# A change to a kernel

A Trainium2 kernel in raw Bass. Each change is traced through the code before it is run; then its result is given, and at the end why.

## The inputs

From the reference program:

~~~python
kernel_name = 'mk_sandwich_d1_jaxref_r8_0ef9d7'
~~~

The reference program's inputs, by name, type and shape:

~~~text
L0_attn_x: float32 [4, 1024, 128]
L0_attn_Wq: float32 [128, 128]
L0_attn_bq: float32 [128]
L0_attn_Wk: float32 [128, 32]
L0_attn_bk: float32 [32]
L0_attn_Wv: float32 [128, 32]
L0_attn_bv: float32 [32]
L0_attn_ln_g: float32 [128]
L0_attn_ln_b: float32 [128]
L0_attn_Wo: float32 [128, 128]
L0_attn_bo: float32 [128]
L0_ffn_Wq: float32 [128, 128]
L0_ffn_bq: float32 [128]
L0_ffn_Wk: float32 [128, 128]
L0_ffn_bk: float32 [128]
L0_ffn_Wv: float32 [128, 128]
L0_ffn_bv: float32 [128]
L0_ffn_Wo: float32 [128, 128]
L0_ffn_bo: float32 [128]
L0_ffn_gW: float32 [128, 8]
L0_ffn_gb: float32 [8]
L0_ffn_W1: float32 [8, 128, 256]
L0_ffn_b1: float32 [8, 256]
L0_ffn_W2: float32 [8, 256, 128]
L0_ffn_b2: float32 [8, 128]
L0_ffn_ln1_g: float32 [128]
L0_ffn_ln1_b: float32 [128]
L0_ffn_ln2_g: float32 [128]
L0_ffn_ln2_b: float32 [128]
~~~

## The kernel

This version passes the check below. Parts that the changes do not touch are left out, as marked.

~~~python
import concourse.bass as bass
from concourse import mybir
from contextlib import ExitStack
FP32 = mybir.dt.float32
BF16 = mybir.dt.bfloat16
ALU = mybir.AluOpType
ACT = mybir.ActivationFunctionType
AX = mybir.AxisListType
B, N, D = 4, 1024, 128
P = 128
H, HD = 16, 8
KVH = 4
E, FF = 8, 256
NT = N // P
HG = 4
UNITS = B * H // HG
UPB = H // HG
CH = 512
NC = N // CH
QPARTS = [0, 0, 0, 1, 1, 2]
KPARTS = [0, 1, 2, 0, 1, 0]
NB = len(QPARTS)
ROWS = NB * HD
MROWS = 3
VW = HG * (HD + 1)
VPAD = 60
SCALE = float(HD) ** -0.5
EPS = 1e-5
NEG = -1e30
LEAD = 4
RING = 3
PRING = 4
TSLOT = 4
def wait(eng, sem, value):
    if isinstance(value, int) and value <= 0:
        return
    eng.wait_ge(sem, value)
class Plan:
    def __init__(self, causal):
        self.causal = causal
        self.steps = [(c, kt) for c in range(NC) for kt in range(NT)
                      if not causal or kt * P < (c + 1) * CH]
        self.n = len(self.steps)
        self.rows = []
        for qt in range(NT):
            for half in range(NC):
                width = min(CH, (qt + 1) * P - half * CH) if causal else CH
                if width > 0:
                    self.rows += [(qt, half, width, g, r) for g in range(2) for r in range(2)]
        self.nr = len(self.rows)
        self.per = self.nr // self.n
        assert self.per == 4 and self.nr == 4 * self.n
        self.used_slots = self.nr + 1
        self.slots = -(-self.used_slots // RING) * RING
    def off(self, c, kt):
        return max(0, kt * P - c * CH) if self.causal else 0
    def first(self, c, kt):
# ... lines 58 to 89 left out
def sandwich(nc, x_d, wq1, bq1, wk1, bk1, wv1, bv1, lng1, lnb1, wo1, bo1,
# ... lines 91 to 93 left out
    def sb(name, shape, dt=FP32):
        return ctx.enter_context(nc.sbuf_tensor(name, shape, dt))
    def dram(name, shape, dt):
        return nc.dram_tensor(name, shape, dt, kind="Internal").ap()
    def sem(name):
        return ctx.enter_context(nc.semaphore(name))
    with ctx:
        q_st = [dram(f"q_st{a}", (UNITS, HG, NB, HD, N), BF16) for a in range(2)]
        k_st = [dram(f"k_st{a}", (UNITS, HG, NB, HD, N), BF16) for a in range(2)]
        v_st = [dram(f"v_st{a}", (UNITS, N, VW), FP32) for a in range(2)]
        o_st = [dram(f"o_st{a}", (UNITS, HG, HD + 1, N), FP32) for a in range(2)]
        wq_s = [sb(f"wq{a}", [P, D]) for a in range(2)]
        wk_s = [sb(f"wk{a}", [P, D]) for a in range(2)]
        wv_s = [sb(f"wv{a}", [P, D]) for a in range(2)]
        wo_s = [sb(f"wo{a}", [P, D]) for a in range(2)]
        bq_s = [sb(f"bq{a}", [P, 1]) for a in range(2)]
        bk_s = [sb(f"bk{a}", [P, 1]) for a in range(2)]
        bv_s = [sb(f"bv{a}", [P, D]) for a in range(2)]
        bo_s = [sb(f"bo{a}", [P, D]) for a in range(2)]
        lng_s, lnb_s = sb("lng", [P, 1]), sb("lnb", [P, 1])
# ... lines 114 to 121 left out
        mask_k = sb("mask_k", [P, P], BF16)
        before_e = sb("before_e", [P, E, E])
        X = sb("X", [P, B, NT * D])
        XH = sb("XH", [P, B, NT * D])
# ... lines 126 to 137 stand in the diff
        res, div = sb("res", [P, NT * D]), sb("div", [P, NT * D])
        QS = [sb(f"QS{p}", [P, 2, N], BF16) for p in range(2)]
        KS = [[sb(f"KS{p}{h}", [P, 2, N], BF16) for h in range(2)] for p in range(2)]
        QR = [[sb(f"QR{p}{h}", [P, 2, N], BF16) for h in range(2)] for p in range(2)]
        KR = [sb(f"KR{p}", [P, 2, N], BF16) for p in range(2)]
        VS = [sb(f"VS{p}", [P, NT, VPAD]) for p in range(2)]
        PR = [sb(f"PR{p}", [P, HG, CH]) for p in range(PRING)]
        OS = [sb(f"OS{c}", [P, CH]) for c in range(NC)]
        mx = [sb(f"mx{p}", [P, NT, 4, 2]) for p in range(2)]
        nm, nm2 = sb("nm", [P, NT * 4]), sb("nm2", [P, NT * 4])
# ... lines 148 to 153 stand in the diff
        acc = [flat(PR[0], k) for k in range(2)]
        hT = [PR[1][:, 2 * k:2 * k + 2, :] for k in range(2)]
        cmp1, cmp2 = (PR[2][:, k, :].rearrange("p (t e f) -> p t e f", t=NT, e=E) for k in range(2))
# ... lines 157 to 160 left out
        PS = ctx.enter_context(nc.psum_tensor("PS", [P, 8, CH], FP32))
        TB = 0
        AC = 4
        RB = 5
        x_loaded = [sem("x_first_loaded"), sem("x_rest_loaded")]
        weights_loaded = [sem(f"weights{a}_loaded") for a in range(2)]
        const_ready = sem("const_ready")
        const_dve = sem("const_dve")
        cleared, CLEARED = sem("cleared"), 4
# ... lines 170 to 189 left out
                     ((l1g_s, l1g), (l1b_s, l1b), (l2g_s, l2g), (l2b_s, l2b))]
        LOADED = [16 * len(part) for part in loads]
        def signals(phase, names):
# ... lines 193 to 200 stand in the diff
        tail = signals("tail", TAIL)
        ATT = ("row_ready row_read chain max_ready scores_a scores_b exp_a exp_b pv_done "
               "acc_copied")
        att = [signals(f"att{a}", ATT) for a in range(2)]
        for a in range(2):
            for name, n in (("row_loaded", 2), ("main_loaded", 2), ("maxrow_loaded", 2), ("o_stored", NC)):
                att[a][name] = [sem(f"att{a}_{name}{p}") for p in range(n)]
        plans = [Plan(True), Plan(False)]
        class Chain:
            def __init__(self, eng, counts, base):
                self.eng, self.counts, self.base, self.n = eng, counts, base, 0
            def link(self, ins):
# ... lines 213 to 244 stand in the diff
            return lambda t: PS[:, bank + t // 4, (t % 4) * D:(t % 4 + 1) * D]
        def wide(v):
            return v[:, :].rearrange("p (a d) -> p a d", a=1).to_broadcast([P, NT, D])
        def banks(bank):
            return PS[:, bank:bank + 2, :].rearrange("p c (t d) -> p (c t) d", d=D)
        def tiles(buf):
# ... lines 251 to 260 stand in the diff
        def transpose_tiles(bank, src):
            for t in range(NT):
                ins = nc.tensor.transpose(PS[:, bank + t // 4, (t % 4) * P:(t % 4 + 1) * P],
                                          src[:, t * P:(t + 1) * P], ident[:, :])
            return ins
        def transpose_outputs(o_banks, l_bank):
            transpose_tiles(o_banks, oT)
            for t in range(NT):
                ins = nc.tensor.transpose(PS[:, l_bank, t * H:(t + 1) * H], lT[:, t * P:(t + 1) * P],
                                          ident[0:H, 0:H])
            return ins
        def load_outputs(sp, signal, a, b):
# ... lines 273 to 464 stand in the diff
                for p in range(2):
                    body(2 * i + p, p, i)
            with eng.Fori(1, UNITS // 2 - 1) as i:
# ... lines 468 to 474 left out
        def att_pe(pe, a):
            S, pl = att[a], plans[a]
            def row_scores(v, vp, vi, r):
# ... lines 478 to 481 left out
                wait(pe, S["row_read"], pl.before(v, x))
                bank = RB + x % RING
# ... lines 484 to 491 left out
            def transpose_maxima(v, vp, stream):
                pe.wait_ge(S["max_ready"], v + 1)
                wait(pe, S["row_read"], pl.before(stream, TSLOT))
                bank = PS[:, RB + TSLOT % RING, :].bitcast(BF16)
# ... lines 496 to 500 left out
            def scores(u, p, i, s, g):
                c, kt = pl.steps[s]
                off = pl.off(c, kt)
                done, signal = (S["exp_a"], S["scores_a"]) if g == 0 else (S["exp_b"], S["scores_b"])
# ... lines 505 to 533 left out
            def body(u, p, i):
                for s in range(pl.n):
                    more = pl.stream(u, s)
                    nxt = (u, p, i, s + 1) if s + 1 < pl.n else (*ahead(u, p, i, 1), 0)
                    run_next = not (isinstance(nxt[0], int) and nxt[0] == UNITS)
                    old = (u, p, s - 1) if s else (u - 1, 1 - p, pl.n - 1)
                    run_old = not (isinstance(old[0], int) and old[0] < 0)
                    def maxima(count):
                        for _ in range(count):
                            while more:
                                v, r = more.pop(0)
                                if r is None:
                                    transpose_maxima(v, (p + 1) % 2, v + 1)
                                else:
                                    d = 1 if s + LEAD < pl.n else 2
                                    _, vp, vi = ahead(u, p, i, d)
                                    row_scores(v, vp, vi, r)
                                    break
                    anew = pl.steps[old[2]][1] == 0
                    if run_next:
                        scores(*nxt, 0)
                    maxima(1)
                    if run_old and not anew:
                        values(*old, 0)
                    maxima(1)
                    if run_next:
                        scores(*nxt, 1)
                    maxima(1)
                    if run_old and not anew:
                        values(*old, 1)
                    maxima(1)
                    if run_old and anew:
                        values(*old, 0)
                        values(*old, 1)
# ... lines 568 to 579 left out
        def att_dve(dve, a):
# ... lines 581 to 590 left out
            def parts_of_max(v, vp):
# ... lines 592 to 601 left out
                ins = nc.vector.tensor_tensor(m4[:, :, :, 2, :], f2, m4[:, :, :, 1, :], ALU.subtract)
# ... lines 603 to 612 left out
            def body(u, p, i):
                for s in range(pl.n):
                    for v, r in pl.stream(u, s):
                        if r is None:
                            _, vp, vi = ahead(u, p, i, 1)
                            rows_of_max(v, vp, vi, v + 1)
                        else:
                            d = 1 if s + LEAD < pl.n else 2
                            row_max(v, (p + d) % 2, r)
# ... lines 622 to 629 left out
        def att_act(act, a):
            S, pl = att[a], plans[a]
            def exps(u, s, g):
                c, kt = pl.steps[s]
                off = pl.off(c, kt)
                ready, signal = (S["scores_a"], S["exp_a"]) if g == 0 else (S["scores_b"], S["exp_b"])
# ... lines 636 to 645 left out
            def body(u, p, i):
                for s in range(pl.n):
                    exps(u, s, 0)
                    exps(u, s, 1)
                    if s == 1 and not (isinstance(u, int) and u == 0):
                        copy_outputs(u - 1, NC - 1)
                    if s > 1 and pl.last(s - 2):
                        copy_outputs(u, pl.steps[s - 2][0])
            pairwise(act, body)
            copy_outputs(UNITS - 1, NC - 1)
        def att_sp(sp, a):
            S, pl = att[a], plans[a]
            def load_stacks(u, q_dst, k_dst, signal):
                for st, dst in ((q_st[a], q_dst), (k_st[a], k_dst)):
                    for hp in range(2):
                        buf = dst[hp] if isinstance(dst, list) else dst
                        sp.dma_start(buf[64 * hp:64 * hp + ROWS, :, :],
                                     st.rearrange("u (g r) c d n -> u r (c d) g n", r=2)[u][hp]
                                     ).then_inc(signal, 16)
            def load_main(u, p):
                load_stacks(u, QS[p], KS[p], S["main_loaded"][p])
                sp.dma_start(VS[p][:, :, 0:VW], v_st[a].rearrange("u (t p) w -> u p t w", p=P)[u]
                             ).then_inc(S["main_loaded"][p], 16)
            def load_row(u, p):
                load_stacks(u, QR[p], KR[p], S["row_loaded"][p])
            def load_maxima(u, p):
                sp.wait_ge(S["row_read"], pl.used(u + 1, TSLOT))
                for hp in range(2):
                    for m in range(MROWS):
                        row = 2 * MROWS * hp + 2 * m
                        sp.dma_start(QS[p][64 * hp + ROWS + m:64 * hp + ROWS + m + 1, :, :],
                                     mrow[p][row:row + 2, :]).then_inc(S["maxrow_loaded"][p], 16)
            def store(u, c):
                sp.wait_ge(S["acc_copied"], NC * u + c + 1)
                for h in range(HG):
                    sp.dma_start(o_st[a][u][h, :, c * CH:(c + 1) * CH], OS[c][32 * h:32 * h + HD + 1, :]
                                 ).then_inc(S["o_stored"][c], 16)
            def body(u, p, i):
                last = isinstance(u, int) and u + 1 >= UNITS
                if not last:
                    sp.wait_ge(S["scores_a"], pl.n * u + 3)
                    load_main(u + 1, 1 - p)
                if not (isinstance(u, int) and u + 2 >= UNITS):
                    sp.wait_ge(S["row_ready"], pl.used(u, pl.nr))
                    load_row(u + 2, p)
                store(u, 0)
# ... lines 692 to 700 stand in the diff
                sp.wait_ge(S["o_stored"][c], 64 * UNITS)
        SLOTS = NC * E
        WORK, SMALL = 5, 7
# ... lines 704 to 710 left out
        def tail_sp(sp):
            S = tail
            def store(b):
                sp.wait_ge(S["out_ready"], b + 1)
                sp.dma_start(out_d.rearrange("b (t p) d -> b p t d", p=P)[b], tiles(res)
                             ).then_inc(S["out_stored"], 16)
            for b in range(B):
                wait(sp, S["ol_psum"], b)
                load_outputs(sp, S["ol_loaded"], 1, b)
            for b in range(B):
                store(b)
            sp.wait_ge(S["out_stored"], 16 * B)
        def tail_dve(dve):
# ... lines 724 to 747 stand in the diff
                    dve.wait_ge(S["xf_ready"], b + 1)
                elif n == 7:
                    dve.wait_ge(S["logit_psum"], b + 1)
# ... lines 751 to 754 left out
                    V.tensor_tensor(lg[:, :, :], lg[:, :, :], rows(gs), ALU.subtract).then_inc(S["shifted"], 1)
# ... lines 756 to 761 left out
                other = ge[:, :, :].rearrange("p t (a e) -> p t a e", a=1).to_broadcast([P, NT, E, E])
# ... lines 763 to 769 left out
                elif n == 10:
                    ch.link(V.reduce_sum(lg[:, :, :], cmp1[:, :, :, :], AX.X))
                    V.scalar_tensor_tensor(wt[b % 2][:, :, :], lg[:, :, :], 2.0, ge[:, :, :], ALU.is_lt,
                                           ALU.mult).then_inc(S["wt_ready"], 1)
                    dve.wait_ge(S["wt_ready"], b + 1)
            def experts(b):
                def add(n):
                    c, e = n // E, n % E
                    y = acc[b % 2]
                    if e == 0:
                        part = slice(c * CH, (c + 1) * CH)
# ... lines 781 to 787 left out
                    for t in range(4):
                        tt = 4 * c + t
                        yt = y[:, tt * D:(tt + 1) * D]
                        ins = V.scalar_tensor_tensor(yt, PS[:, 2 + n % 2, t * D:(t + 1) * D],
                                                     wt[b % 2][:, tt, e:e + 1], yt, ALU.mult, ALU.add)
                    ins.then_inc(S["e_added"], 1)
                return add
            def after(b, n):
# ... lines 796 to 813 stand in the diff
            for n in range(SLOTS):
                before(0, n)
            for b in range(B):
                pieces(dve, b, before, experts(b), after)
            for n in range(SLOTS):
# ... lines 819 to 828 stand in the diff
                if n == 1:
# ... lines 830 to 836 stand in the diff
                elif n == 8:
                    act.wait_ge(S["shifted"], b + 1)
                    nc.scalar.activation(ge[:, :, :], lg[:, :, :], ACT.Exp).then_inc(S["exp_ready"], 1)
# ... lines 840 to 842 left out
            def relus(m):
                e = m % E
                for f in range(2):
                    act.wait_ge(S["h_psum"], 2 * m + f + 1)
                    nc.scalar.activation(hT[m % 2][:, f, :], PS[:, f, :], ACT.Relu,
                                         bias=b1_s[:, e, f:f + 1]).then_inc(S["h_ready"], 1)
            def experts(b):
                def next_relus(n):
                    if SLOTS * b + n + 1 < SLOTS * B:
                        relus(SLOTS * b + n + 1)
# ... lines 853 to 859 stand in the diff
            for b in range(B):
                pieces(act, b, before, experts(b), after)
            for n in range(SLOTS):
                after(B - 1, n)
        def tail_pe(pe):
            S = tail
            def before(b, n):
                if n == 0:
                    pe.wait_ge(S["ol_loaded"], 32 * (b + 1))
                    wait(pe, S["wT_ready"], b)
                    transpose_outputs(WORK, SMALL).then_inc(S["ol_psum"], 1)
                elif n == 1:
                    pe.wait_ge(S["o_ready"], b + 1)
                    transpose_tiles(WORK, div).then_inc(S["on_psum"], 1)
# ... lines 874 to 879 left out
                elif n == 6:
                    pe.wait_ge(S["xf_ready"], b + 1)
                    transpose_tiles(WORK, xf[b % 2]).then_inc(S["xf_psum"], 1)
                elif n == 7:
                    pe.wait_ge(S["xt_ready"], b + 1)
# ... lines 885 to 894 left out
            def hidden(m):
                b, c, e = m // SLOTS, m % SLOTS // E, m % E
                if m == 0 or m % SLOTS == 0:
                    pe.wait_ge(S["xt_ready"], b + 1)
                for f in range(2):
                    wait(pe, S["h_ready"], 2 * (m - 1) + f + 1)
# ... lines 901 to 903 left out
            def second(m):
                e = m % E
                pe.wait_ge(S["h_ready"], 2 * m + 2)
                wait(pe, S["e_added"], m - 1)
# ... lines 908 to 913 left out
            def bias(b, c):
                pe.wait_ge(S["wT_ready"], b + 1)
                wait(pe, S["acc_begun"], NC * b + c)
# ... lines 917 to 936 left out
        def _(sp):
            sp.dma_start(spread(X[:, 0, :]), x_view[0]).then_inc(x_loaded[0], 16)
            for dst, src in loads[0]:
                sp.dma_start(dst, src, allow_slow_non_contiguous=True).then_inc(weights_loaded[0], 16)
            for b in range(1, B):
# ... lines 942 to 951 stand in the diff
        def _(dve):
            for p in range(2):
                nc.vector.memset(mx[p][:, :, :, :], 3e38)
# ... lines 955 to 966 left out
        def _(act):
# ... lines 968 to 973 left out
        def _(pool):
# ... lines 975 to 986 left out
            nc.gpsimd.memset(vsb[:, :, :, :], 1.0).then_inc(cleared, 1)
            for buf in (*KS[0], *KS[1], *QR[0], *QR[1], *QS, *KR, *VS):
                ins = nc.gpsimd.memset(buf[:, :, :], 0.0)
            for h in range(2):
                ins.then_inc(cleared, 1)
                pool.wait_ge(cleared, h + 2)
# ... lines 993 to 999 left out
        def _(pe):
# ... lines 1001 to 1023 left out
~~~

## The check

Each version is built for the chip and then run in the instruction-level simulator with its race detector on. The run must end, and the outputs must be finite and agree with the reference within bounds. A version can fail by a data race, a semaphore race, a deadlock, NaN or inf, wrong values, a read of memory that it has not written, or a refusal by the build. The simulator fills memory that was never written with NaN and refuses most reads of bytes that still belong to an earlier tile.

## Change 1, to the kernel above

~~~diff
--- before.py
+++ after.py
@@ -126,12 +126,8 @@
         xT = sb("xT", [P, N])
         nat = sb("nat", [P, NT * D])
         nat2 = sb("nat2", [P, NT * D])
-        bnst = sb("bnst", [P, NT, 6])
-        mean, dif = sb("mean", [P, NT]), sb("dif", [P, NT])
-        std = sb("std", [P, NT])
-        rstd = sb("rstd", [P, NT])
-        qf = [sb("qf", [P, N]), sb("kf", [P, N])]
-        parts = [[sb(f"part{t}{j}", [P, N], BF16) for j in range(3)] for t in range(2)]
+        bnst, dif = sb("bnst", [P, NT, 6]), sb("dif", [P, NT])
+        mean, std, rstd = ([sb(f"{name}{k}", [P, NT]) for k in range(2)] for name in ("mean", "std", "rstd"))
         vsb = sb("vsb", [P, NT, H, HD + 1])
         oT, lT, rl = sb("oT", [P, N]), sb("lT", [H, N]), sb("rl", [P, NT * H])
         bqs_s = [sb(f"bqs{a}", [P, 1]) for a in range(2)]
@@ -148,6 +144,15 @@
         mparts = [sb(f"mparts{p}", [P, NT, 2, MROWS, 2], BF16) for p in range(2)]
         mrow = [sb(f"mrow{p}", [4 * MROWS, N], BF16) for p in range(2)]
         flat = lambda buf, k: buf[:, 2 * k:2 * k + 2, :].rearrange("p a n -> p (a n)")
+        norm = [nat[:, :], flat(PR[0], 0)]
+        work = [nat2[:, :], flat(PR[0], 1)]
+        featT = [xT[:, :], flat(PR[1], 0)]
+        qf = [[sb(f"{name}f", [P, N])[:, :], other] for name, other in
+              (("q", flat(PR[1], 1)), ("k", flat(PR[2], 0)))]
+        parts = [[[sb(f"part{t}{j}", [P, N], BF16)[:, :] for j in range(3)] for t in range(2)],
+                 [[part[:, 2 * k:2 * k + 2, :].rearrange("p a n -> p (a n)").bitcast(BF16)[:, i * N:(i + 1) * N]
+                   for part, k, i in row] for row in
+                  (((PR[2], 1, 0), (PR[2], 1, 1), (PR[3], 0, 0)), ((PR[3], 0, 1), (PR[3], 1, 0), (PR[3], 1, 1)))]]
         lg, ge = sb("lg", [P, NT, E]), sb("ge", [P, NT, E])
         wt = [sb(f"wt{p}", [P, NT, E]) for p in range(2)]
         gs = sb("gs", [P, NT])
@@ -193,8 +198,11 @@
             return {name: sem(f"{phase}_{name}") for name in names.split()}
         PREP = ("chain ol_loaded ol_psum o_ready var_ready std_ready ln_ready ln_psum lnt_ready y_psum "
                 "bqs_ready x_ready x_kept xh_ready xh_kept xt_psum xt_ready q_psum k_psum v_psum q_taken k_taken "
-                "q_rounded k_rounded q_rest k_rest q_parts k_parts v_ready qst_stored kst_stored vst_stored")
+                "q_first k_first q_second k_second q_rest k_rest q_parts k_parts v_ready vst_stored")
         prep = [signals(f"prep{a}", PREP) for a in range(2)]
+        for a in range(2):
+            for name in ("qst_stored", "kst_stored"):
+                prep[a][name] = [sem(f"prep{a}_{name}{k}") for k in range(2)]
         TAIL = ("chain ol_loaded ol_psum o_ready on_psum on_ready y_psum var_ready std_ready xf_ready "
                 "xf_psum xt_ready logit_psum shifted exp_ready wt_ready wt_psum wT_ready bias_psum "
                 "acc_begun h_psum h_ready e_psum e_added out_ready out_stored")
@@ -213,32 +221,39 @@
                 self.n += 1
                 ins.then_inc(self.counts, 1)
                 self.eng.wait_ge(self.counts, self.base + self.n)
-        def variance(chain, src, S):
-            for t in range(NT):
-                ins = nc.vector.bn_stats(bnst[:, t, :], src(t))
-            chain.link(ins)
-            mean_e, sq_e, mean_o, sq_o = (bnst[:, :, k] for k in (1, 2, 4, 5))
-            nc.vector.tensor_tensor(mean[:, :], mean_e, mean_o, ALU.add)
-            nc.vector.tensor_tensor(dif[:, :], mean_e, mean_o, ALU.subtract)
-            chain.link(nc.vector.scalar_tensor_tensor(std[:, :], sq_e, D * EPS, sq_o, ALU.add, ALU.add))
-            nc.vector.tensor_scalar(mean[:, :], mean[:, :], 0.5, None, ALU.mult)
-            chain.link(nc.vector.scalar_tensor_tensor(dif[:, :], dif[:, :], D / 4.0, dif[:, :],
-                                                      ALU.mult, ALU.mult))
-            nc.vector.tensor_tensor(std[:, :], std[:, :], dif[:, :], ALU.add).then_inc(S["var_ready"], 1)
-        def deviation(dve, chain, S, at):
-            dve.wait_ge(S["std_ready"], at)
-            chain.link(nc.vector.reciprocal(rstd[:, :], std[:, :]))
-        def norm_stats(dve, chain, src, S, at):
-            variance(chain, src, S)
-            deviation(dve, chain, S, at)
-        def root(act, S, at):
-            act.wait_ge(S["var_ready"], at)
-            nc.scalar.activation(std[:, :], std[:, :], ACT.Sqrt, scale=1.0 / D).then_inc(S["std_ready"], 1)
-        def normalise(dst, src):
-            for t in range(NT):
-                ins = nc.vector.tensor_scalar(dst[:, t * D:(t + 1) * D], src(t),
-                                              mean[:, t:t + 1], rstd[:, t:t + 1], ALU.subtract, ALU.mult)
-            return ins
+        class Norms:
+            def __init__(self, S):
+                self.S, self.n = S, 0
+            def ask(self, chain, src):
+                k = self.n % 2
+                self.n += 1
+                for t in range(NT):
+                    ins = nc.vector.bn_stats(bnst[:, t, :], src(t))
+                chain.link(ins)
+                mean_e, sq_e, mean_o, sq_o = (bnst[:, :, j] for j in (1, 2, 4, 5))
+                nc.vector.tensor_tensor(mean[k][:, :], mean_e, mean_o, ALU.add)
+                nc.vector.tensor_tensor(dif[:, :], mean_e, mean_o, ALU.subtract)
+                chain.link(nc.vector.scalar_tensor_tensor(std[k][:, :], sq_e, D * EPS, sq_o, ALU.add, ALU.add))
+                nc.vector.tensor_scalar(mean[k][:, :], mean[k][:, :], 0.5, None, ALU.mult)
+                chain.link(nc.vector.scalar_tensor_tensor(dif[:, :], dif[:, :], D / 4.0, dif[:, :],
+                                                          ALU.mult, ALU.mult))
+                nc.vector.tensor_tensor(std[k][:, :], std[k][:, :], dif[:, :], ALU.add
+                                        ).then_inc(self.S["var_ready"], 1)
+                return self.n
+            def root(self, act):
+                k = self.n % 2
+                self.n += 1
+                act.wait_ge(self.S["var_ready"], self.n)
+                nc.scalar.activation(std[k][:, :], std[k][:, :], ACT.Sqrt, scale=1.0 / D
+                                     ).then_inc(self.S["std_ready"], 1)
+            def normalise(self, dve, chain, n, dst, src):
+                k = (n - 1) % 2
+                dve.wait_ge(self.S["std_ready"], n)
+                chain.link(nc.vector.reciprocal(rstd[k][:, :], std[k][:, :]))
+                for t in range(NT):
+                    ins = nc.vector.tensor_scalar(dst[:, t * D:(t + 1) * D], src(t), mean[k][:, t:t + 1],
+                                                  rstd[k][:, t:t + 1], ALU.subtract, ALU.mult)
+                return ins
         def tile(buf):
             return lambda t: buf[:, t * D:(t + 1) * D]
         def psum_tile(bank):
@@ -251,10 +266,10 @@
             return buf[:, :].rearrange("p (t d) -> p t d", d=D)
         def spread(x):
             return x.rearrange("p (t d) -> p t d", d=D)
-        def divide(chain, o_banks, l_bank, signal):
+        def divide(chain, dst, o_banks, l_bank, signal):
             chain.link(nc.vector.reciprocal(rl[:, :], PS[:, l_bank, 0:NT * H]))
             nc.vector.tensor_tensor(
-                div[:, :].rearrange("p (h d) -> p h d", d=HD),
+                dst.rearrange("p (h d) -> p h d", d=HD),
                 PS[:, o_banks:o_banks + 2, :].rearrange("p c (h d) -> p (c h) d", d=HD),
                 rl[:, :].rearrange("p (h a) -> p h a", a=1).to_broadcast([P, NT * H, HD]),
                 ALU.mult).then_inc(signal, 1)
@@ -273,192 +288,196 @@
             view = o_st[a].rearrange("(b u) j r n -> b (u j) r n", u=UPB)[b]
             sp.dma_start(oT[:, :], view[:, 0:HD, :]).then_inc(signal, 16)
             sp.dma_start(lT[:, :], view[:, HD, :]).then_inc(signal, 16)
-        def batches(eng, body):
-            body(0, True)
-            with eng.Fori(1, B) as b:
-                body(b, False)
-        V_BANKS = (2, 7)
+        STEPS, K_BANK, V_BANK = 9, 4, 6
+        def staggered(a, step):
+            first, apart = (0, 3) if a else (3, 1)
+            for g in range(STEPS - first + apart * (B - 1)):
+                for b in range(B):
+                    if first <= first + g - apart * b < STEPS:
+                        step(b, first + g - apart * b)
         def prep_dve(dve, a):
-            S = prep[a]
-            per = [4, 15][a]
+            S, V = prep[a], nc.vector
+            ch, norms, asked = Chain(dve, S["chain"], 0), Norms(S), {}
+            dve.wait_ge(cleared, 1)
             dve.wait_ge(weights_loaded[a], LOADED[a])
-            dve.wait_ge(cleared, 1)
-            nc.vector.tensor_scalar(bqs_s[a][:, :], bq_s[a][:, :], SCALE, None, ALU.mult
-                                    ).then_inc(S["bqs_ready"], 1)
-            def start(b, first):
-                ch = Chain(dve, S["chain"], b * per)
-                if a == 1:
+            V.tensor_scalar(bqs_s[a][:, :], bq_s[a][:, :], SCALE, None, ALU.mult).then_inc(S["bqs_ready"], 1)
+            def step(b, s):
+                y, h, q = work[b % 2], norm[b % 2], qf[0][b % 2]
+                q0, q1, q2 = parts[b % 2][0]
+                if s == 0:
                     dve.wait_ge(S["ol_psum"], b + 1)
-                    divide(ch, 0, 5, S["o_ready"])
+                    wait(dve, S["x_kept"], b - 1)
+                    divide(ch, y, 2 * (b % 2), V_BANK + 1, S["o_ready"])
                     dve.wait_ge(S["o_ready"], b + 1)
-                    norm_stats(dve, ch, tile(div), S, 3 * b + 1)
-                    normalise(div, tile(div)).then_inc(S["ln_ready"], 1)
-                    if not first:
-                        finish(b - 1)
-                        dve.wait_ge(S["x_kept"], b)
+                    asked[b] = norms.ask(ch, tile(y))
+                elif s == 1:
+                    norms.normalise(dve, ch, asked[b], y, tile(y)).then_inc(S["ln_ready"], 1)
+                elif s == 2:
                     dve.wait_ge(S["y_psum"], b + 1)
-                    ch.link(nc.vector.tensor_tensor(tiles(nat2), banks(5), wide(bo_s[0]), ALU.add))
-                    norm_stats(dve, ch, tile(nat2), S, 3 * b + 2)
-                    ch.link(normalise(nat2, tile(nat2)))
-                    nc.vector.tensor_tensor(nat2[:, :], X[:, b, :], nat2[:, :], ALU.add).then_inc(S["x_ready"], 1)
+                    ch.link(V.tensor_tensor(spread(y), banks(2 * (b % 2)), wide(bo_s[0]), ALU.add))
+                    asked[b] = norms.ask(ch, tile(y))
+                elif s == 3 and a == 1:
+                    ch.link(norms.normalise(dve, ch, asked[b], y, tile(y)))
+                    V.tensor_tensor(y, X[:, b, :], y, ALU.add).then_inc(S["x_ready"], 1)
                     dve.wait_ge(S["x_ready"], b + 1)
-                    norm_stats(dve, ch, tile(nat2), S, 3 * b + 3)
-                else:
-                    dve.wait_ge(x_loaded[0] if first else x_loaded[1], 16 if first else 16 * (B - 1))
-                    norm_stats(dve, ch, tile(X[:, b, :]), S, b + 1)
-                if a == 1 and not first:
-                    dve.wait_ge(S["xh_kept"], b)
-                if not first:
-                    dve.wait_ge(S["xt_psum"], b)
-                normalise(nat, tile(X[:, b, :] if a == 0 else nat2)).then_inc(S["xh_ready"], 1)
-                if a == 0 and not first:
-                    finish(b - 1)
-                assert ch.n == per, ch.n
-            def finish(b):
-                q, (q0, q1, q2) = qf[0][:, :], [x[:, :] for x in parts[0]]
-                dve.wait_ge(S["q_rounded"], 2 * b + 1)
-                nc.vector.tensor_tensor(q, q, q0, ALU.subtract).then_inc(S["q_rest"], 1)
-                dve.wait_ge(S["v_psum"], b + 1)
-                if not (isinstance(b, int) and b == 0):
-                    dve.wait_ge(S["vst_stored"], b * (16 * UPB))
-                for c in range(2):
-                    ins = nc.vector.tensor_tensor(
-                        vsb[:, 4 * c:4 * c + 4, :, 0:HD],
-                        PS[:, V_BANKS[c], :].rearrange("p (t h d) -> p t h d", t=4, d=HD),
-                        bv_s[a][:, :].rearrange("p (a h d) -> p a h d", a=1, d=HD).to_broadcast([P, 4, H, HD]),
-                        ALU.add)
-                ins.then_inc(S["v_ready"], 1)
-                dve.wait_ge(S["q_rounded"], 2 * b + 2)
-                nc.vector.tensor_tensor(q2, q, q1, ALU.subtract).then_inc(S["q_parts"], 1)
-            batches(dve, start)
-            finish(B - 1)
+                    asked[b] = norms.ask(ch, tile(y))
+                elif s == 3:
+                    if b < 2:
+                        dve.wait_ge(x_loaded[b], 16 if b == 0 else 16 * (B - 1))
+                    asked[b] = norms.ask(ch, tile(X[:, b, :]))
+                elif s == 4:
+                    if a == 1:
+                        wait(dve, S["xh_kept"], b - 1)
+                    wait(dve, S["xt_psum"], b - 1)
+                    norms.normalise(dve, ch, asked[b], h, tile(y if a else X[:, b, :])
+                                    ).then_inc(S["xh_ready"], 1)
+                elif s == 6:
+                    dve.wait_ge(S["v_psum"], b + 1)
+                    wait(dve, S["vst_stored"], 16 * UPB * b)
+                    for c in range(2):
+                        ins = V.tensor_tensor(
+                            vsb[:, 4 * c:4 * c + 4, :, 0:HD],
+                            PS[:, V_BANK + c, :].rearrange("p (t h d) -> p t h d", t=4, d=HD),
+                            bv_s[a][:, :].rearrange("p (a h d) -> p a h d", a=1, d=HD).to_broadcast([P, 4, H, HD]),
+                            ALU.add)
+                    ins.then_inc(S["v_ready"], 1)
+                elif s == 7:
+                    dve.wait_ge(S["q_first"], b + 1)
+                    V.tensor_tensor(q, q, q0, ALU.subtract).then_inc(S["q_rest"], 1)
+                elif s == 8:
+                    dve.wait_ge(S["q_second"], b + 1)
+                    V.tensor_tensor(q2, q, q1, ALU.subtract).then_inc(S["q_parts"], 1)
+            staggered(a, step)
             if a == 1:
                 dve.wait_ge(S["x_kept"], B)
                 dve.wait_ge(S["xh_kept"], B)
         def prep_act(act, a):
-            S = prep[a]
+            S, norms = prep[a], Norms(prep[a])
             act.wait_ge(weights_loaded[a], LOADED[a])
             act.wait_ge(S["bqs_ready"], 1)
-            def start(b, first):
-                if a == 1:
-                    root(act, S, 3 * b + 1)
+            def step(b, s):
+                w, x, (q, k) = 2 * (b % 2), featT[b % 2], (qf[0][b % 2], qf[1][b % 2])
+                two = PS[:, w:w + 2, :].rearrange("p c n -> p (c n)")
+                if s == 1:
+                    norms.root(act)
+                elif s == 2:
                     act.wait_ge(S["ln_psum"], b + 1)
-                    for c in range(2):
-                        ins = nc.scalar.activation(xT[:, c * CH:(c + 1) * CH], PS[:, 3 + c, :], ACT.Identity,
-                                                   scale=lng_s[:, :], bias=lnb_s[:, :])
-                    ins.then_inc(S["lnt_ready"], 1)
-                    if not first:
-                        finish(b - 1)
-                    root(act, S, 3 * b + 2)
-                    act.wait_ge(S["x_ready"], b + 1)
-                    nc.scalar.copy(X[:, b, :], nat2[:, :]).then_inc(S["x_kept"], 1)
-                    root(act, S, 3 * b + 3)
-                else:
-                    root(act, S, b + 1)
-                    if not first:
-                        finish(b - 1)
-                act.wait_ge(S["xt_psum"], b + 1)
-                for c in range(2):
-                    ins = nc.scalar.copy(xT[:, c * CH:(c + 1) * CH], PS[:, 3 + c, :])
-                ins.then_inc(S["xt_ready"], 1)
-                if a == 1:
-                    nc.scalar.copy(XH[:, b, :], nat[:, :]).then_inc(S["xh_kept"], 1)
-                act.wait_ge(S["q_psum"], b + 1)
-                if not first:
-                    act.wait_ge(S["q_parts"], b)
-                nc.scalar.activation(qf[0][:, :], PS[:, 5:7, :], ACT.Identity, scale=SCALE,
-                                     bias=bqs_s[a][:, :]).then_inc(S["q_taken"], 1)
-                act.wait_ge(S["k_psum"], b + 1)
-                if not first:
-                    act.wait_ge(S["k_parts"], b)
-                nc.scalar.activation(qf[1][:, :], PS[:, 3:5, :], ACT.Identity,
-                                     bias=bk_s[a][:, :]).then_inc(S["k_taken"], 1)
-                if not first:
-                    act.wait_ge(S["qst_stored"], b * (16 * NB))
-                    act.wait_ge(S["kst_stored"], b * (16 * NB))
-                act.wait_ge(S["q_taken"], b + 1)
-                nc.scalar.copy(parts[0][0][:, :], qf[0][:, :]).then_inc(S["q_rounded"], 1)
-                act.wait_ge(S["k_taken"], b + 1)
-                nc.scalar.copy(parts[1][0][:, :], qf[1][:, :]).then_inc(S["k_rounded"], 1)
-            def finish(b):
-                act.wait_ge(S["q_rest"], b + 1)
-                nc.scalar.copy(parts[0][1][:, :], qf[0][:, :]).then_inc(S["q_rounded"], 1)
-                act.wait_ge(S["k_rest"], b + 1)
-                nc.scalar.copy(parts[1][1][:, :], qf[1][:, :]).then_inc(S["k_rounded"], 1)
-            batches(act, start)
-            finish(B - 1)
+                    nc.scalar.activation(x, two, ACT.Identity, scale=lng_s[:, :], bias=lnb_s[:, :]
+                                         ).then_inc(S["lnt_ready"], 1)
+                elif s == 3 and a == 1:
+                    norms.root(act)
+                elif s == 4:
+                    if a == 1:
+                        act.wait_ge(S["x_ready"], b + 1)
+                        nc.scalar.copy(X[:, b, :], work[b % 2]).then_inc(S["x_kept"], 1)
+                    norms.root(act)
+                elif s == 5:
+                    act.wait_ge(S["xt_psum"], b + 1)
+                    nc.scalar.copy(x, two).then_inc(S["xt_ready"], 1)
+                    if a == 1:
+                        nc.scalar.copy(XH[:, b, :], norm[b % 2]).then_inc(S["xh_kept"], 1)
+                elif s == 6:
+                    act.wait_ge(S["q_psum"], b + 1)
+                    wait(act, S["q_parts"], b - 1)
+                    nc.scalar.activation(q, two, ACT.Identity, scale=SCALE, bias=bqs_s[a][:, :]
+                                         ).then_inc(S["q_taken"], 1)
+                    act.wait_ge(S["k_psum"], b + 1)
+                    wait(act, S["k_parts"], b - 1)
+                    nc.scalar.activation(k, PS[:, K_BANK:K_BANK + 2, :].rearrange("p c n -> p (c n)"),
+                                         ACT.Identity, bias=bk_s[a][:, :]).then_inc(S["k_taken"], 1)
+                    wait(act, S["qst_stored"][b % 2], 16 * NB * (b // 2))
+                    act.wait_ge(S["q_taken"], b + 1)
+                    nc.scalar.copy(parts[b % 2][0][0], q).then_inc(S["q_first"], 1)
+                    wait(act, S["kst_stored"][b % 2], 16 * NB * (b // 2))
+                    act.wait_ge(S["k_taken"], b + 1)
+                    nc.scalar.copy(parts[b % 2][1][0], k).then_inc(S["k_first"], 1)
+                elif s == 8:
+                    act.wait_ge(S["q_rest"], b + 1)
+                    nc.scalar.copy(parts[b % 2][0][1], q).then_inc(S["q_second"], 1)
+                    act.wait_ge(S["k_rest"], b + 1)
+                    nc.scalar.copy(parts[b % 2][1][1], k).then_inc(S["k_second"], 1)
+            staggered(a, step)
         def prep_pe(pe, a):
             S = prep[a]
             pe.wait_ge(weights_loaded[a], LOADED[a])
-            def start(b, first):
-                if a == 1:
+            def step(b, s):
+                w, x = 2 * (b % 2), featT[b % 2]
+                if s == 0:
                     pe.wait_ge(S["ol_loaded"], 32 * (b + 1))
-                    if not first:
-                        pe.wait_ge(S["q_taken"], b)
-                    transpose_outputs(0, 5).then_inc(S["ol_psum"], 1)
+                    wait(pe, S["q_taken"], b - 1)
+                    wait(pe, S["v_ready"], b - 1)
+                    transpose_outputs(w, V_BANK + 1).then_inc(S["ol_psum"], 1)
+                elif s == 1:
                     pe.wait_ge(S["ln_ready"], b + 1)
-                    if not first:
-                        pe.wait_ge(S["k_taken"], b)
-                    transpose_tiles(3, div).then_inc(S["ln_psum"], 1)
+                    transpose_tiles(w, work[b % 2]).then_inc(S["ln_psum"], 1)
+                elif s == 2:
                     pe.wait_ge(S["lnt_ready"], b + 1)
                     for t in range(NT):
-                        ins = nc.tensor.matmul(PS[:, 5 + t // 4, (t % 4) * D:(t % 4 + 1) * D],
-                                               xT[:, t * P:(t + 1) * P], wo_s[0][:, :], start=True, stop=True)
+                        ins = nc.tensor.matmul(PS[:, w + t // 4, (t % 4) * D:(t % 4 + 1) * D],
+                                               x[:, t * P:(t + 1) * P], wo_s[0][:, :], start=True, stop=True)
                     ins.then_inc(S["y_psum"], 1)
-                pe.wait_ge(S["xh_ready"], b + 1)
-                if not first:
-                    pe.wait_ge(S["k_taken"], b)
-                transpose_tiles(3, nat).then_inc(S["xt_psum"], 1)
-                pe.wait_ge(S["xt_ready"], b + 1)
-                if not first:
-                    pe.wait_ge(S["q_taken"], b)
-                for bank, w, signal in ((5, wq_s[a], S["q_psum"]), (3, wk_s[a], S["k_psum"])):
-                    for c in range(2):
-                        ins = nc.tensor.matmul(PS[:, bank + c, :], w[:, :], xT[:, c * CH:(c + 1) * CH],
-                                               start=True, stop=True)
-                    ins.then_inc(signal, 1)
-                if not first:
-                    pe.wait_ge(S["v_ready"], b)
-                for t in range(NT):
-                    ins = nc.tensor.matmul(PS[:, V_BANKS[t // 4], (t % 4) * D:(t % 4 + 1) * D],
-                                           xT[:, t * P:(t + 1) * P], wv_s[a][:, :], start=True, stop=True)
-                ins.then_inc(S["v_psum"], 1)
-            batches(pe, start)
+                elif s == 4:
+                    pe.wait_ge(S["xh_ready"], b + 1)
+                    wait(pe, S["q_taken"], b - 1)
+                    transpose_tiles(w, norm[b % 2]).then_inc(S["xt_psum"], 1)
+                elif s == 5:
+                    pe.wait_ge(S["xt_ready"], b + 1)
+                    wait(pe, S["k_taken"], b)
+                    for bank, weights, signal in ((w, wq_s[a], S["q_psum"]), (K_BANK, wk_s[a], S["k_psum"])):
+                        for c in range(2):
+                            ins = nc.tensor.matmul(PS[:, bank + c, :], weights[:, :], x[:, c * CH:(c + 1) * CH],
+                                                   start=True, stop=True)
+                        ins.then_inc(signal, 1)
+                    wait(pe, S["v_ready"], b)
+                    if a == 1:
+                        pe.wait_ge(S["o_ready"], min(b + 2, B))
+                    for t in range(NT):
+                        ins = nc.tensor.matmul(PS[:, V_BANK + t // 4, (t % 4) * D:(t % 4 + 1) * D],
+                                               x[:, t * P:(t + 1) * P], wv_s[a][:, :], start=True, stop=True)
+                    ins.then_inc(S["v_psum"], 1)
+            staggered(a, step)
         def prep_pool(pool, a):
             S = prep[a]
-            with pool.Fori(0, B) as b:
-                k, (k0, k1, k2) = qf[1][:, :], [x[:, :] for x in parts[1]]
-                pool.wait_ge(S["k_rounded"], 2 * b + 1)
-                nc.gpsimd.tensor_tensor(k, k, k0, ALU.subtract).then_inc(S["k_rest"], 1)
-                pool.wait_ge(S["k_rounded"], 2 * b + 2)
-                nc.gpsimd.tensor_tensor(k2, k, k1, ALU.subtract).then_inc(S["k_parts"], 1)
-        def prep_sp(sp, a):
+            def step(b, s):
+                k, (k0, k1, k2) = qf[1][b % 2], parts[b % 2][1]
+                if s == 7:
+                    pool.wait_ge(S["k_first"], b + 1)
+                    nc.gpsimd.tensor_tensor(k, k, k0, ALU.subtract).then_inc(S["k_rest"], 1)
+                elif s == 8:
+                    pool.wait_ge(S["k_second"], b + 1)
+                    nc.gpsimd.tensor_tensor(k2, k, k1, ALU.subtract).then_inc(S["k_parts"], 1)
+            staggered(a, step)
+        def prep_sp(sp, a, early):
             S = prep[a]
-            def start(b, first):
-                if a == 1:
-                    if not first:
-                        sp.wait_ge(S["ol_psum"], b)
-                    load_outputs(sp, S["ol_loaded"], 0, b)
-                if not first:
-                    store(b - 1)
             def store(b):
+                sp.wait_ge(S["v_ready"], b + 1)
+                vals = v_st[a].rearrange("(b u) (t p) w -> b u p t w", u=UPB, p=P)[b]
+                for u in range(UPB):
+                    sp.dma_start(vals[u], vsb[:, :, HG * u:HG * u + HG, :].rearrange("p t h d -> p t (h d)")
+                                 ).then_inc(S["vst_stored"], 16)
                 for st, which, pt, signal, ready in (
-                        (q_st[a], QPARTS, parts[0], S["qst_stored"], S["q_parts"]),
-                        (k_st[a], KPARTS, parts[1], S["kst_stored"], S["k_parts"])):
+                        (q_st[a], QPARTS, parts[b % 2][0], S["qst_stored"], S["q_parts"]),
+                        (k_st[a], KPARTS, parts[b % 2][1], S["kst_stored"], S["k_parts"])):
                     sp.wait_ge(ready, b + 1)
                     view = st.rearrange("(b u) j c d n -> b c (u j) d n", u=UPB)[b]
                     for c in range(NB):
-                        sp.dma_start(view[c], pt[which[c]][:, :]).then_inc(signal, 16)
-                sp.wait_ge(S["v_ready"], b + 1)
-                view = v_st[a].rearrange("(b u) (t p) w -> b u p t w", u=UPB, p=P)[b]
-                for u in range(UPB):
-                    sp.dma_start(view[u], vsb[:, :, HG * u:HG * u + HG, :].rearrange("p t h d -> p t (h d)")
-                                 ).then_inc(S["vst_stored"], 16)
-            batches(sp, start)
-            store(B - 1)
-            sp.wait_ge(S["qst_stored"], B * 16 * NB)
-            sp.wait_ge(S["kst_stored"], B * 16 * NB)
-            sp.wait_ge(S["vst_stored"], B * 16 * UPB)
+                        sp.dma_start(view[c], pt[which[c]]).then_inc(signal[b % 2], 16)
+            if a == 1:
+                for b in range(B):
+                    wait(sp, S["ol_psum"], b)
+                    load_outputs(sp, S["ol_loaded"], 0, b)
+            store(0)
+            store(1)
+            sp.wait_ge(S["qst_stored"][0], 16 * NB)
+            sp.wait_ge(S["kst_stored"][0], 16 * NB)
+            sp.wait_ge(S["vst_stored"], 16 * UPB)
+            early()
+            store(2)
+            store(3)
+            for k in range(2):
+                sp.wait_ge(S["qst_stored"][k], 16 * NB * (B // 2))
+                sp.wait_ge(S["kst_stored"][k], 16 * NB * (B // 2))
+            sp.wait_ge(S["vst_stored"], 16 * UPB * B)
         CHAIN = 4
         def pairwise(eng, body):
             for i in (0,):
@@ -692,9 +711,13 @@
                 if not last:
                     load_maxima(u + 1, 1 - p)
                 store(u, 1)
-            load_row(0, 0)
-            load_main(0, 0)
-            load_row(1, 1)
+            def first_loads():
+                if a == 0:
+                    sp.wait_ge(cleared, CLEARED)
+                load_row(0, 0)
+                load_row(1, 1)
+                load_main(0, 0)
+            prep_sp(sp, a, first_loads)
             load_maxima(0, 0)
             pairwise(sp, body)
             for c in range(NC):
@@ -724,24 +747,20 @@
             S, V = tail, nc.vector
             ch = Chain(dve, S["chain"], 0)
             rows = lambda v: v[:, :].rearrange("p (t a) -> p t a", a=1).to_broadcast([P, NT, E])
-            roots = [0]
-            def ask_root(src):
-                variance(ch, src, S)
-                roots[0] += 1
+            norms = Norms(S)
             def before(b, n):
                 x = xf[b % 2]
                 if n == 0:
                     dve.wait_ge(S["ol_psum"], b + 1)
-                    divide(ch, WORK, SMALL, S["o_ready"])
+                    divide(ch, div[:, :], WORK, SMALL, S["o_ready"])
                 elif n == 2:
                     dve.wait_ge(S["y_psum"], b + 1)
                     ch.link(V.tensor_tensor(tiles(x), banks(WORK), wide(bo_s[1]), ALU.add))
                     ch.link(V.tensor_tensor(x[:, :], x[:, :], XH[:, b, :], ALU.add))
                 elif n == 3:
-                    ask_root(tile(x))
+                    norms.ask(ch, tile(x))
                 elif n == 4:
-                    deviation(dve, ch, S, roots[0])
-                    ch.link(normalise(x, tile(x)))
+                    ch.link(norms.normalise(dve, ch, norms.n, x, tile(x)))
                     ch.link(V.tensor_tensor(tiles(x), tiles(x), wide(l1g_s), ALU.mult))
                 elif n == 5:
                     V.tensor_tensor(tiles(x), tiles(x), wide(l1b_s), ALU.add).then_inc(S["xf_ready"], 1)
@@ -796,18 +815,16 @@
                 y = acc[b % 2]
                 if n == 11:
                     dve.wait_ge(S["e_added"], SLOTS * (b + 1))
-                    ask_root(tile(y))
+                    norms.ask(ch, tile(y))
                 elif n == 12:
-                    deviation(dve, ch, S, roots[0])
-                    ch.link(normalise(y, tile(y)))
+                    ch.link(norms.normalise(dve, ch, norms.n, y, tile(y)))
                 elif n == 13:
                     ch.link(V.tensor_tensor(spread(y), spread(y), wide(l2g_s), ALU.mult))
                     ch.link(V.tensor_tensor(spread(y), spread(y), wide(l2b_s), ALU.add))
                 elif n == 14:
-                    ask_root(tile(y))
+                    norms.ask(ch, tile(y))
                 elif n == 15:
-                    deviation(dve, ch, S, roots[0])
-                    ch.link(normalise(y, tile(y)))
+                    ch.link(norms.normalise(dve, ch, norms.n, y, tile(y)))
                     wait(dve, S["out_stored"], 16 * b)
                     V.tensor_tensor(res[:, :], y[:, :], X[:, b, :], ALU.add).then_inc(S["out_ready"], 1)
                     dve.wait_ge(S["out_ready"], b + 1)
@@ -819,10 +836,7 @@
                 after(B - 1, n)
         def tail_act(act):
             S = tail
-            roots = [0]
-            def next_root():
-                roots[0] += 1
-                root(act, S, roots[0])
+            norms = Norms(S)
             def take(dst, src, signal):
                 nc.scalar.copy(dst, src).then_inc(signal, 1)
             def before(b, n):
@@ -830,7 +844,7 @@
                     act.wait_ge(S["on_psum"], b + 1)
                     take(oN, PS[:, WORK:WORK + 2, :].rearrange("p c n -> p (c n)"), S["on_ready"])
                 elif n == 4:
-                    next_root()
+                    norms.root(act)
                 elif n == 6:
                     act.wait_ge(S["xf_psum"], b + 1)
                     take(xTs[b % 2], PS[:, WORK:WORK + 2, :].rearrange("p c n -> p (c n)"), S["xt_ready"])
@@ -853,7 +867,7 @@
                 return next_relus
             def after(b, n):
                 if n in (12, 15):
-                    next_root()
+                    norms.root(act)
             for n in range(SLOTS):
                 before(0, n)
             relus(0)
@@ -942,10 +956,7 @@
                 sp.dma_start(spread(X[:, b, :]), x_view[b]).then_inc(x_loaded[1], 16)
             for dst, src in loads[1]:
                 sp.dma_start(dst, src, allow_slow_non_contiguous=True).then_inc(weights_loaded[1], 16)
-            prep_sp(sp, 0)
-            sp.wait_ge(cleared, CLEARED)
             att_sp(sp, 0)
-            prep_sp(sp, 1)
             att_sp(sp, 1)
             tail_sp(sp)
         @block.vector
~~~

### Trace

1. The hunks, in order:
- Buffers: `mean`, `std`, `rstd` are doubled. The old `qf` and `parts` declarations go.
- Overlays: `norm`, `work`, `featT`, `qf` and `parts` get second copies in PR[0]..PR[3].
- Semaphores: `q_first`, `q_second`, `k_first`, `k_second` replace the rounded counts. `qst_stored` and `kst_stored` are split by parity.
- `Norms` replaces variance, deviation and root. `divide` takes a destination.
- Prep on DVE, ACT, PE and Pool becomes unrolled `staggered` steps, with q in banks 0-3, k in 4-5 and v in 6-7.
- `prep_sp` stores by batch and calls `early()` between `store(1)` and `store(2)`.
- `att_sp` passes `first_loads` as `early`. The tail uses `Norms`. The main SP block drops its `prep_sp` calls and its `cleared` wait.

2. Space and overlays. The natural copies of q, k and the six parts keep their former sizes. The second copies lie in PR, and only three [P, NT] fp32 buffers are added, 96 bytes. PR[2] index 1 gives 4096 bytes, or two BF16 rows of 1024. PR[3] gives four, so all six parts are disjoint. The other fp32 views are disjoint too: PR[0] holds norm and work, PR[1] holds featT and q, and PR[2] index 0 holds k.

3. `Norms` order. For a=1 a step is s = g - 3b. DVE asks at s=0, 2, 3 and ACT roots at s=1, 3, 4. At g=3 DVE normalises request 2, asks 3 for batch 0, then asks 4 for batch 1. At g=4 ACT roots 3, then 4, in that order. DVE consumes request 3 before request 5 reuses its buffer. For a=0, g=1 normalises request 1, then asks request 2. The per-request semaphore waits cover the dependencies across engines.

4. PSUM reuse inside prep. Could batch 1's denominators in bank 7 be overwritten by batch 0's values? Step 5 waits for `o_ready` at `min(b + 2, B)`, which is 2 for batch 0, so `divide` has finished. Batch 2's `transpose_outputs` uses banks 0, 1 and 7. It waits for `q_taken` 1 and `v_ready` 1, so batch 0's q and v have been read. K of batch b waits for `k_taken` b, and V waits for `v_ready` b. These conflicts close.

5. Can prep stall? For a=0, b=3, s=6 is at g=6, and DVE waits `vst_stored` 192. `store(2)` supplies the third group, after `store(1)`, which needs `q_parts` and `k_parts` at 2. Batch 1's step 8 precedes batch 3's step 6 within g=6 on DVE and ACT, so those counts are reachable. `prep_sp` adds waits on batch-0 stores ahead of `early()`, which for a=0 waits on `cleared` 4. The printed pool clears do not depend on attention; the fourth increment is in lines left out. For a=1, the SP output loads need `ol_psum` 3 at most, reached at g=6, before any value write needs a store. No printed cycle appears.

6. Is `vst_stored >= 64` ambiguous after `store(1)`? The Trainium skill's DMA page warns that two DMAs in flight can both fill one count. Here DVE itself waits `vst_stored` at 64 before writing batch 1's `vsb`, and `store(1)` waits `v_ready` 2. The first four V transfers therefore land before the second four issue. The q and k counts are split by parity, so 96 on index 0 means `store(0)` alone. Units 0 and 1 both lie in batch 0, so the early DRAM reads are ordered after their writes.

7. Can ACT exponentials overwrite PR parts that `store(3)` still reads? `load_maxima(0, 0)` still follows the full `prep_sp`, including its 192-count waits on both parities. The main scores consume the maximum rows in QS, though their exact waits are omitted. No PR fault is shown here.

8. What does the early row load release on PE? Formerly it followed the complete `prep_sp`, which waited for all four batches' `q_parts`, `k_parts` and `v_ready`. Now `load_row(0, 0)` follows only `store(1)`, plus waits for batch 0's stores. Its completion carries knowledge of `v_ready` 2, `q_parts` 2 and `k_parts` 2. It carries no knowledge of `k_taken` 4 or `v_ready` 4.

9. PE's final prep step is b=3, s=5. It writes K to banks 4-5 and signals `k_psum` 4. After waiting `v_ready` 3, it writes V to banks 6-7 and signals `v_psum` 4. It never waits for the consumers of those last results. ACT's last reader is `PS[:, K_BANK:K_BANK + 2, :]` followed by `k_taken` 4; DVE's is `PS[:, V_BANK + c, :]` followed by `v_ready` 4.

10. Attention's row scores use `bank = RB + x % RING`, hence 5, 6, 7 for x=0, 1, 2. Their printed reuse guard is `wait(pe, S["row_read"], pl.before(v, x))`. That semaphore belongs to attention and counts its own row reads; for the first x=0, 1 and 2 there is no earlier row read to wait for, so it puts nothing after prep's last K or V reads. The x=0 write can hit bank 5 while ACT reads K, and x=1 and x=2 can hit the banks DVE reads as V.

11. Does engine order restore the missing edge? For a=0, ACT's batch-1 step 8 comes before batch 3's step 6 in g=6. SP can get `k_parts` 2 while `k_taken` 4 is outstanding. DVE similarly signals `q_parts` 2 before batch 3's V read. For a=1 the gap is wider: batch 1 ends at g=11, while batch 3 reaches step 6 at g=15. Its row stacks can be resident well before PE ends prep. PE then has only its own order, while ACT must still read q of two banks before it reads k. The Trainium skill's PSUM page says TensorE against an ACT or DVE access to the same bank and quadrant is a collision, with no arbitration.

12. Could a guard sit elsewhere? The start of `att_pe`'s issue sequence and the PE block are among the left-out lines. No printed line there waits for prep's last readers, and the diff adds none. The old full-store chain supplied that order and the change removes it.

13. Remaining places. The tail's requests at n=3, 11 and 14 match ACT's roots at n=4, 12 and 15. Attention a=0 waits for all `o_stored` before a=1's prep, so the early a=1 loads do not overwrite live stacks.

14. The strongest finding is the lost edge from batch 3's K and V reads to the first row-score writes in banks 5-7. It is a memory race between engines, with overwritten projections as a possible consequence. Space, stall and semaphore checks show nothing earlier. The forecast is a data race, with the omitted PE lines as the main uncertainty.

Verdict before the run: it fails with a data race (chance of passing: 24 in 100).

### Result

The version failed with a data race.

~~~text
PsumBankConflict: PSUM bank conflict (core 0): PE WRITE(PS) and the earlier Activation READ(PS) both use PSUM bank 5, partitions 0-31, and nothing orders them: the earlier instruction is Activation instruction #26 and engine PE is only synchronized with Activation instructions through #24.
Prior Instruction I-4558 : ACT Activation wait:S[prep0_k_parts]>=2 out=[dt.float32@PR2_set:[[2048, 128], [1, 1024]]] in=[dt.float32@PS_set+2048:[[4096, 128], [1, 1024]], dt.float32@bk0_set:[[1, 128], [1, 1]], 1, 0] func=ActivationFunctionType.Identity  update:S[prep0_k_taken]++1
Current Instruction I-6257 :  PE Matmult wait:S[att0_row_loaded0]>=64 out=[dt.float32@PS_set+2560:[[4096, 128], [1, 128]]] in=[dt.bfloat16@KR0_set:[[2048, 128], [1, 128]], dt.bfloat16@QR00_set:[[2048, 128], [1, 128]]] start_tensor_calc=True stop_tensor_calc=False tile_size=(128, 128) tile_position=(0, 0) 
~~~

## Trying a fix

Steps 8 to 10 found this. PE I-6257 is the x=0 row-score write to bank 5, behind att0_row_loaded0 at 64; Activation #26, I-4558, is the K reader signalling prep0_k_taken, while PE knows Activation only through #24. PE must wait for all final prep reads.

~~~diff
--- before.py
+++ after.py
@@ -437,4 +437,7 @@
                     ins.then_inc(S["v_psum"], 1)
             staggered(a, step)
+            pe.wait_ge(S["q_taken"], B)
+            pe.wait_ge(S["k_taken"], B)
+            pe.wait_ge(S["v_ready"], B)
         def prep_pool(pool, a):
             S = prep[a]
~~~

The waits at 4 order the last q, K and V reads before attention writes on PE, in both phases. Each is a final count, so no later increment can disturb it. DVE needs vst_stored 192 before v_ready 4; SP supplies it in store(2), after early loads that need nothing from PE's attention. No cycle appears, and no space is added. A second fault hidden in the left-out attention lines is the main risk. Chance of passing: 82 in 100.

The patched version passed the check.

The pass confirms that the three waits leave no simulated fault, in either phase; the patched version was not run on a chip. The patch cures the fault and keeps the early loads. It gives up the overlap of the first row scores with prep's last reads, and with batch 2's V stores, since `v_ready` 4 needs `vst_stored` 192. No run tested a wait alone, and `q_taken` precedes `k_taken` on ACT anyway.

## Why change 1 failed

The deciding rule comes from the message and the Trainium skill's PSUM page: two engines on one bank and quadrant need an order. That page reports an error and wrong data on a collision, so a run on the chip could go wrong too; this version was not run there.

Before the change `load_row(0, 0)` followed the whole of `prep_sp`, whose waits for all four batches put the last projection reads before the row load.

The trace in hindsight. The forecast was right, and steps 8 to 10 decided it. Step 12 left open a guard in the omitted PE lines; the result settles that none orders this pair. The V half of step 10, banks 6 and 7 against DVE, is likely but not named by the message; the patched version waits on `v_ready` too. Steps 5 and 7 leaned partly on omitted lines (the fourth `cleared` increment, the maximum-row waits); the later pass shows no simulated failure there.

To carry over. When a load that gates the next phase is moved ahead of the previous phase's final stores, list which last PSUM reads its old waits implied, and check that the reusing engine's writes to those banks are still ordered after them, by a wait of its own or through another chain.
